# A change to a kernel

A Trainium2 kernel in Tile. Each change is traced through the code before it is run; then its result is given, and at the end why.

## The inputs

The reference program's inputs, by name, type and shape:

~~~text
x: float32 [32, 64, 256]
ctx_2048: float32 [32, 64, 256]
mask_1xSxS2_ff0: float32 [1, 64, 64]
L0_attn_Wq: float32 [256, 256]
L0_attn_Wk: float32 [256, 128]
L0_attn_Wv: float32 [256, 128]
L0_attn_Wo: float32 [256, 256]
L0_attn_lam_q1: float32 [8]
L0_attn_lam_k1: float32 [8]
L0_attn_lam_q2: float32 [8]
L0_attn_lam_k2: float32 [8]
L0_attn_g: float32 [16]
L0_xattn_W: float32 [64, 64]
L0_ffn_select_weight: float32 [8, 256, 8]
L0_ffn_select_mean_diff: float32 [8, 256]
L0_ffn_imp_center: float32 [8]
L0_ffn_imp_slope: float32 [8]
L0_ffn_lora_update: float32 [8, 256, 8]
L0_ffn_lora_degen: float32 [8, 256, 8]
L0_ffn_bias_w: float32 [8, 256]
L0_ffn_debias_w: float32 [8, 256]
L1_attn_A_log: float32 [32]
L1_attn_D: float32 [32]
L1_attn_B_w: float32 [64, 256]
L1_attn_B_b: float32 [64]
L1_attn_C_w: float32 [64, 256]
L1_attn_C_b: float32 [64]
L1_attn_dt_w: float32 [32, 256]
L1_attn_dt_b: float32 [32]
L1_attn_out_w: float32 [256, 256]
L1_attn_out_b: float32 [256]
L1_xattn_Wq: float32 [256, 2048]
L1_xattn_bq: float32 [2048]
L1_xattn_Wk: float32 [256, 512]
L1_xattn_bk: float32 [512]
L1_xattn_Wv: float32 [256, 512]
L1_xattn_bv: float32 [512]
L1_xattn_Wo: float32 [2048, 256]
L1_xattn_qn_w: float32 [128]
L1_xattn_kn_w: float32 [128]
L1_ffn_Wg: float32 [8, 256, 256]
L1_ffn_Wu: float32 [8, 256, 256]
L1_ffn_Wd: float32 [8, 256, 256]
L1_ffn_Ga: float32 [2, 256, 64]
L1_ffn_Gb: float32 [2, 64, 256]
L1_ffn_Ua: float32 [2, 256, 64]
L1_ffn_Ub: float32 [2, 64, 256]
L1_ffn_Da: float32 [2, 256, 64]
L1_ffn_Db: float32 [2, 64, 256]
L1_ffn_Wr: float32 [256, 8]
L1_ffn_temperature: float32 [1]
~~~

## The kernel

This version passes the check below. Parts that the changes do not touch are left out, as marked.

~~~python
import math
from contextlib import ExitStack
import numpy as np
import concourse.bass as bass
import concourse.tile as tile
from concourse import mybir
from concourse._compat import with_exitstack
F32 = mybir.dt.float32
F32R = mybir.dt.float32r
BF16 = mybir.dt.bfloat16
AF = mybir.ActivationFunctionType
ALU = mybir.AluOpType
AX = mybir.AxisListType
PSUM = bass.MemoryType.PSUM
P = 128
NT = 16
E = 256
FMAX = float(np.finfo(np.float32).max)
LN_EPS = 1e-5
RMS_EPS = 1e-6
LAMBDA_INIT = 0.8 - 0.6 * math.exp(-0.3 * 12)
SELU_L = 1.0507009873554804934193349852946
SELU_A = 1.6732632423543772848170429916717
ZC = 1.0 / math.e
ZL = 0.5 - math.log(4.0 / 3.0)
ZU = 0.5
def shape_constants():
# ... lines 28 to 37 left out
    for n, t in (("rotc", c8), ("rots", s8)):
        full = np.concatenate([np.tile(t * sc, (1, 32)), np.tile(t, (1, 16))], 1)
# ... lines 40 to 61 left out
    c["desc8"] = np.tile(np.arange(8, 0, -1, dtype=f), (P, 1))
    c["hsel"] = np.tile((np.arange(32)[None, :] == np.arange(4)[:, None]).astype(f).reshape(1, 128), (P, 1))
    return c
CONST_COLS = {k: v.shape[1] for k, v in shape_constants().items()}
CONST_OFF = {}
# ... lines 67 to 70 left out
CONST_N = _o
def const_array():
    return np.concatenate(list(shape_constants().values()), 1)
def f32(ap):
    return ap.bitcast(F32)
class Ctx:
    pass
class Banks:
    def __init__(self, k, st, name, **bufs):
        self.pool = st.enter_context(k.tc.tile_pool(name=name, bufs=1, space=PSUM, reuse_waits="tile"))
        self.bufs = bufs
    def tile(self, shape, dt, tag, name):
        return self.pool.tile(shape, dt, tag=tag, name=name, bufs=self.bufs[tag])
def bcast(ap, axis, n):
    a = ap.unsqueeze(axis)
    s = list(a.shape)
    s[axis] = n
    return a.broadcast_to(s)
def mm3(nc, ps, terms):
    ops = []
    for lh, ll, rh, rl in terms:
        ops += [(lh, rh), (lh, rl), (ll, rh)]
    n = len(ops)
    for i, (l, r) in enumerate(ops):
        nc.tensor.matmul(ps, lhsT=l, rhs=r, start=i == 0, stop=i == n - 1)
def mm1(nc, ps, terms):
    n = len(terms)
    for i, (l, r) in enumerate(terms):
        nc.tensor.matmul(ps, lhsT=l, rhs=r, start=i == 0, stop=i == n - 1)
def const_tile(k, pool, name, dtype=F32):
    nc = k.nc
    n = CONST_COLS[name]
    t = pool.tile([P, n], F32, name=f"c_{name}")
    nc.sync.dma_start(t, k.a["consts"][:, CONST_OFF[name] : CONST_OFF[name] + n])
    if dtype is F32:
        return t
    r = pool.tile([P, n], F32R, name=f"r_{name}")
    nc.vector.tensor_copy(r, t)
    return r
def split_weight(k, pool, src, name, eng=None):
    nc = k.nc
    hi = pool.tile(list(src.shape), F32R, name=f"{name}_hi")
    lo = pool.tile(list(src.shape), F32R, name=f"{name}_lo")
    nc.scalar.copy(hi, src)
    (eng or nc.gpsimd).tensor_tensor(lo, src, f32(hi), ALU.subtract)
    return hi, lo
def stage(k, shape, name):
    return k.stage.tile(shape, F32, tag="stage", name=name)
def bcast_row(k, pool, ap1d, n, name):
    t = pool.tile([P, n], F32, name=name)
    k.nc.sync.dma_start(t, ap1d.partition_broadcast(P))
    return t
def layernorm(k, pool, t, bufs=8, tag="xn"):
    nc = k.nc
    xt = k.x[:, t, :]
    st = pool.tile([P, 6], F32, tag="ln_st", name="ln_st", bufs=3)
    mv = pool.tile([P, 2], F32, tag="ln_mv", name="ln_mv", bufs=3)
    rs = pool.tile([P, 2], F32, tag="ln_rs", name="ln_rs", bufs=3)
    nc.vector.bn_stats(st, xt)
    nc.vector.bn_aggr(mv, st)
    nc.scalar.activation(rs[:, 0:1], mv[:, 1:2], AF.Ln, bias=k.ln_eps)
    nc.scalar.activation(rs[:, 1:2], rs[:, 0:1], AF.Exp, scale=-0.5)
    xn = pool.tile([P, E], F32, tag=tag, name=tag, bufs=bufs)
    nc.vector.tensor_scalar(xn, xt, mv[:, 0:1], rs[:, 1:2], ALU.subtract, ALU.mult)
    return xn
def transpose2(k, xn):
    nc = k.nc
    ps = k.ps.tile([P, 2, P], F32, tag="b1", name="xT_ps")
    for c in range(2):
        nc.tensor.transpose(ps[:, c, :], xn[:, c * P : (c + 1) * P], k.ident)
    return ps
def split_psum(k, pool, ps, shape, tag, bufs=3):
    nc = k.nc
    hi = pool.tile(shape, F32R, tag=f"{tag}h", name=f"{tag}h", bufs=bufs)
    lo = pool.tile(shape, F32R, tag=f"{tag}l", name=f"{tag}l", bufs=bufs)
    nc.scalar.copy(hi, ps)
    nc.vector.tensor_tensor(lo, ps, f32(hi), ALU.subtract)
    return hi, lo
def idle(n):
    for _ in range(n):
        yield
def drive(makers, every, ahead=None):
    todo, active, step = list(makers), [], 0
    while todo or active:
        if todo and step % every == 0:
            active.append(todo.pop(0)())
        step += 1
        for g in list(active):
            try:
                next(g)
            except StopIteration:
                active.remove(g)
        if ahead is not None:
            next(ahead, None)
    if ahead is not None:
        for _ in ahead:
            pass
def load_x(k, ts):
    xin = k.a["x"].rearrange("(t b) s e -> t (b s) e", b=2)
    for t in ts:
        k.nc.sync.dma_start(k.x[:, t, :], xin[t])
def l0_attn(k, ahead=None):
    nc, a = k.nc, k.a
    with ExitStack() as st:
        cp = st.enter_context(k.tc.tile_pool(name="a_c", bufs=1, reuse_waits="tile"))
        wp = st.enter_context(k.tc.tile_pool(name="a_w", bufs=3, reuse_waits="tile"))
        k.ps = Banks(k, st, "a_p", b1=2, s=2, p=2, av=1)
        wqkv = cp.tile([P, 2, 512], F32, name="wqkv")
# ... lines 179 to 185 left out
        cap = const_tile(k, cp, "cap")
        load_x(k, range(2, NT))
        wo = cp.tile([P, 2, E], F32, name="wo0")
        nc.sync.dma_start(wo, a["L0_attn_Wo"].rearrange("(c p) n -> p c n", p=P))
        gcol = cp.tile([P, 1], F32, name="gcol")
# ... lines 191 to 194 left out
        pr = cp.tile([P, 2, 8], F32, name="lam_pr")
        nc.vector.tensor_tensor(pr[:, 0, :], lq[0], lq[1], ALU.mult)
        nc.vector.tensor_tensor(pr[:, 1, :], lq[2], lq[3], ALU.mult)
        ls = cp.tile([P, 2], F32, name="lam_s")
        nc.vector.tensor_reduce(ls, pr, AX.X, ALU.add)
        nc.scalar.activation(ls, ls, AF.Exp)
        nlam = cp.tile([P, 1], F32, name="nlam")
# ... lines 202 to 204 left out
        for i in range(4):
            v = cp.tile([P, 2, 8, 34], F32, name=f"vbd{i}")
# ... lines 207 to 210 left out
        def tile_gen(t):
# ... lines 212 to 216 left out
            qkv = k.ps.tile([P, 512], F32, tag="b1", name="qkv")
# ... lines 218 to 225 left out
            t1 = wp.tile([P, 384], F32, tag="a_t1", name="a_t1")
            t2 = wp.tile([P, 384], F32, tag="a_t2", name="a_t2")
# ... lines 228 to 233 left out
            qk = wp.tile([P, 384], F32, tag="a_qk", name="a_qk")
# ... lines 235 to 242 left out
            tps = k.ps.tile([P, 3, P], F32, tag="b1", name="qkT_ps")
            for j in range(3):
                nc.tensor.transpose(tps[:, j, :], qk[:, j * P : j * P + P], k.ident)
            qT = wp.tile([P, 2, 2, 64], F32, tag="a_qT", name="a_qT")
            kT = wp.tile([P, P], F32, tag="a_kT", name="a_kT")
# ... lines 248 to 250 left out
            for b in range(2):
                kbd = wp.tile([P, 16, 64], F32, tag="a_kbd", name="a_kbd", bufs=3)
# ... lines 253 to 259 left out
            def scores(b):
                s1 = wp.tile([P, 16, 64], F32, tag="a_s1", name="a_s1", bufs=3)
                for n in range(2):
                    hs = slice(8 * n, 8 * n + 8)
                    sps = k.ps.tile([P, 8, 64], F32, tag="s", name="a_s")
                    nc.tensor.matmul(
                        sps, lhsT=qT[:, b].rearrange("p j s -> p (j s)"), rhs=kbds[b][:, hs, :], start=True, stop=True
                    )
                    nc.vector.scalar_tensor_tensor(s1[:, hs, :], sps, -FMAX, bcast(cap, 1, 8), ALU.max, ALU.min)
                mx = wp.tile([P, 16], F32, tag="a_mx", name="a_mx", bufs=3)
                nc.vector.tensor_reduce(mx, s1, AX.X, ALU.max)
                nc.gpsimd.tensor_tensor(s1, s1, bcast(mx, 2, 64), ALU.subtract)
                nc.scalar.activation(s1, s1, AF.Exp)
                s1s[b] = s1
            def values(b):
                s1 = s1s[b]
                pT = wp.tile([P, 8, P], F32, tag="a_pTs", name="a_pTs")
                for n in range(2):
                    pps = k.ps.tile([P, 4, P], F32, tag="p", name="a_pT")
                    for m in range(4):
                        i = 8 * n + 2 * m
                        nc.tensor.transpose(pps[:, m, :], s1[:, i : i + 2, :].rearrange("p i s -> p (i s)"), k.ident)
                    nc.scalar.copy(pT[:, 4 * n : 4 * n + 4, :], pps)
                for m in range(8):
                    for j in range(2):
                        nc.tensor.matmul(
                            av[64 * b : 64 * b + 64, j, 34 * m : 34 * m + 34],
                            lhsT=pT[:, m, 64 * j : 64 * j + 64],
                            rhs=vbd[:, b, m, :],
                            start=True,
                            stop=True,
                        )
# ... lines 292 to 294 left out
            av = k.ps.tile([P, 2, 512], F32, tag="av", name="a_av")
# ... lines 296 to 298 left out
            avv = av[:, :, 0:272].rearrange("p j (i d) -> p j i d", d=17)
            rc = wp.tile([P, 2, 16], F32, tag="a_rc", name="a_rc")
            nc.vector.reciprocal(rc, avv[:, :, :, 16])
            nc.vector.tensor_scalar(rc[:, 1, :], rc[:, 1, :], nlam, None, ALU.mult)
            o0 = wp.tile([P, 16, 16], F32, tag="a_o0", name="a_o0")
            o1 = wp.tile([P, 16, 16], F32, tag="a_o1", name="a_o1")
            nc.vector.tensor_tensor(o0, avv[:, 0, :, 0:16], bcast(rc[:, 0, :], 2, 16), ALU.mult)
            nc.vector.tensor_tensor(o1, avv[:, 1, :, 0:16], bcast(rc[:, 1, :], 2, 16), ALU.mult)
            nc.gpsimd.tensor_tensor(o0, o0, o1, ALU.add)
            nc.scalar.activation(o1, o0, AF.Square)
            ss = wp.tile([P, 16], F32, tag="a_ss", name="a_ss")
            nc.vector.tensor_reduce(ss, o1, AX.X, ALU.add)
            nc.scalar.activation(ss, ss, AF.Ln, bias=k.rms_eps, scale=1.0 / 16)
            nc.scalar.activation(ss, ss, AF.Exp, scale=-0.5)
            nc.gpsimd.tensor_tensor(o0, o0, bcast(ss, 2, 16), ALU.mult)
            yield
            ops = transpose2(k, o0.rearrange("p i d -> p (i d)"))
            oT = wp.tile([P, 2, P], F32, tag="a_oT", name="a_oT")
            nc.scalar.copy(oT, ops)
            yield
            yps = k.ps.tile([P, E], F32, tag="b1", name="a_y")
            mm1(nc, yps, [(oT[:, c, :], wo[:, c, :]) for c in range(2)])
            nc.vector.tensor_tensor(k.x[:, t, :], k.x[:, t, :], yps, ALU.add)
        drive([lambda t=t: tile_gen(t) for t in range(NT)], 1, ahead)
def xattn0_setup(k, cp):
    nc, a = k.nc, k.a
    c = k.xc = Ctx()
    c.kops, c.vops, c.zs = [], [], []
    yield from idle(4)
    for i in range(3):
        kop = cp.tile([P, 4, 4, E], F32R, name=f"kop{i}")
        for g in range(4):
            nc.gpsimd.memset(f32(kop[:, g]), 0.0)
            yield
        for h in range(4):
            nc.gpsimd.memset(f32(kop[32 * h : 32 * h + 32, :, h, :]), 1.0)
            yield
        c.kops.append(kop)
    for i in range(2):
        v = cp.tile([P, 2, 2, 4, 2, 32], F32, name=f"vop{i}")
        nc.gpsimd.memset(v, 0.0)
        for j in range(2):
            nc.gpsimd.memset(v[:, :, :, :, j, 16 + j : 17 + j], 1.0)
        c.vops.append(v)
        yield
        z = cp.tile([P, 2, 16, 32], BF16, name=f"zm{i}")
        nc.gpsimd.memset(z, 0.0)
        c.zs.append(z)
        yield
    c.selx = const_tile(k, cp, "selx", F32R)
    c.idb = cp.tile([P, P], BF16, name="x_idb")
    nc.vector.tensor_copy(c.idb, k.ident)
    c.bsel = const_tile(k, cp, "bsel")
    yield
    w64 = cp.tile([64, 64], F32, name="w64")
    nc.sync.dma_start(w64, a["L0_xattn_W"])
    wsp = cp.tile([64, 4, 32], F32, name="wsp")
    nc.gpsimd.memset(wsp, 0.0)
    nc.vector.tensor_copy(wsp[:, :, 0:16], w64.rearrange("o (g c) -> o g c", c=16))
    wps = k.ps.tile([P, 64], F32, tag="b1", name="x_wps")
    nc.tensor.transpose(wps, wsp.rearrange("o g c -> o (g c)"), k.ident[0:64, 0:64])
    c.wT = cp.tile([P, 64], F32, name="x_wT")
    nc.vector.tensor_copy(c.wT, wps)
def l0_xattn(k, ahead=None):
    nc, a = k.nc, k.a
    ctx = a["ctx_2048"]
    c_ = k.xc
    with ExitStack() as st:
        wp = st.enter_context(k.tc.tile_pool(name="x_w", bufs=2, reuse_waits="tile"))
        k.ps = Banks(k, st, "x_p", s=5, b1=2, y=1)
        dp = st.enter_context(k.tc.tile_pool(name="x_d", bufs=1, space=bass.MemoryType.DRAM))
        def tile_gen(t):
            craw = wp.tile([P, E], F32, tag="x_craw", name="x_craw", bufs=5)
            nc.sync.dma_start(craw, ctx[2 * t : 2 * t + 2].rearrange("b c n -> (b c) n"))
            xn = layernorm(k, wp, t)
            yield from idle(8)
            ch = wp.tile([P, E], F32R, tag="x_ch", name="x_ch")
            cl = wp.tile([P, E], F32R, tag="x_cl", name="x_cl")
            nc.scalar.copy(ch, craw)
            nc.gpsimd.tensor_tensor(cl, craw, f32(ch), ALU.subtract)
            scr = dp.tile([16, 3, 8, E], F32, tag="x_scr", name="x_scr", bufs=3)
            for r, src in enumerate((ch, cl, ch)):
                nc.sync.dma_start(scr[:, r], f32(src))
            xs = wp.tile([P, 2, E], F32R, tag="x_xs", name="x_xs", bufs=4)
# ... lines 383 to 393 left out
            qop = wp.tile([P, 4, E], F32R, tag="x_qop", name="x_qop", bufs=3)
            for gg in range(2):
                yield
                qp = k.ps.tile([P, 2, E], F32, tag="b1", name="x_q")
# ... lines 398 to 403 left out
            mneg = wp.tile([P, 2, 16], F32, tag="x_mneg", name="x_mneg")
            for g in range(4):
                for qc in range(2):
                    for n in range(2):
                        sps = k.ps.tile([P, 2, E], F32, tag="s", name="x_s")
# ... lines 409 to 419 left out
            mr = wp.tile([P, 2, 2, 16], F32, tag="x_mr", name="x_mr")
# ... lines 421 to 424 left out
            qom = wp.tile([P, 4, E], F32R, tag="x_qom", name="x_qom")
            yield from idle(2)
            cps = k.ps.tile([P, 2, P], F32, tag="b1", name="xT_ps")
# ... lines 428 to 436 left out
            for gg in range(2):
                zp = k.ps.tile([P, 2, E], F32, tag="b1", name="x_z")
# ... lines 439 to 451 left out
            for b in range(2):
                yps = k.ps.tile([P, E], F32, tag="y", name="x_y")
                for kc in range(2):
                    pT = wp.tile([P, 8, E], F32, tag="x_pT", name="x_pT", bufs=3)
                    for hg in range(2):
                        g = 2 * b + hg
                        for n in range(2):
                            sps = k.ps.tile([P, 2, E], F32, tag="s", name="x_st")
# ... lines 460 to 480 left out
                ys = wp.tile([P, E], F32, tag="x_ys", name="x_ys", bufs=4)
                nc.vector.tensor_copy(ys, yps)
                yss.append(ys)
            for b in range(2):
                yield
                ys = yss[b]
                rps = k.ps.tile([P, E], F32, tag="b1", name="x_r")
                nc.tensor.matmul(rps, lhsT=c_.bsel, rhs=ys, start=True, stop=True)
                rs = wp.tile([P, E], F32, tag="x_rs", name="x_rs")
# ... lines 490 to 493 left out
            ups = k.ps.tile([P, E], F32, tag="b1", name="x_u")
            for b in range(2):
                nc.tensor.matmul(ups[64 * b : 64 * b + 64, :], lhsT=c_.wT, rhs=yss[b], start=True, stop=True)
            mn = wp.tile([P, E], F32, tag="x_mn", name="x_mn")
            rl = wp.tile([P, E], F32, tag="x_rl", name="x_rl")
# ... lines 499 to 506 left out
        drive([lambda t=t: tile_gen(t) for t in range(NT)], 8, ahead)
def ffn0_setup(k, cp):
    nc, a = k.nc, k.a
    desc8 = const_tile(k, cp, "desc8")
    slope = bcast_row(k, cp, a["L0_ffn_imp_slope"], 8, "slope")
    center = bcast_row(k, cp, a["L0_ffn_imp_center"], 8, "center")
    w = cp.tile([P, 2, 136], F32, name="f_w0")
    prod = cp.tile([P, 2, 136], F32, name="f_prod")
    dg = cp.tile([P, 2, 64], F32, name="f_dg")
    yield
    for c in range(2):
        for dst, n in ((w[:, c, 0:64], "select_weight"), (w[:, c, 64:128], "lora_update"), (dg[:, c, :], "lora_degen")):
            nc.sync.dma_start(
                dst.rearrange("p (n s) -> p n s", s=8),
                a[f"L0_ffn_{n}"][:, c * P : c * P + P, :].rearrange("n p s -> p n s"),
            )
    md = stage(k, [8, 2, E], "f_md")
    nc.sync.dma_start(md[:, 0, :], a["L0_ffn_select_mean_diff"])
    nc.sync.dma_start(md[:, 1, :], a["L0_ffn_debias_w"])
    yield
    mps = k.ps.tile([P, 2, 2, 8], F32, tag="b1", name="f_mps")
    for i in range(2):
        for c in range(2):
            nc.tensor.transpose(mps[:, i, c, :], md[:, i, c * P : c * P + P], k.ident[0:8, 0:8])
    mT = cp.tile([P, 2, 2, 8], F32, name="f_mT")
    nc.vector.tensor_copy(mT, mps)
    nc.vector.tensor_copy(w[:, :, 128:136], mT[:, 0])
    yield
    for c in range(2):
        for i in range(2):
            nc.vector.tensor_tensor(
                prod[:, c, 64 * i : 64 * i + 64].rearrange("p (n s) -> p n s", s=8),
                w[:, c, 64 * i : 64 * i + 64].rearrange("p (n s) -> p n s", s=8),
                bcast(mT[:, i, c, :], 2, 8),
                ALU.mult,
            )
        nc.vector.tensor_tensor(prod[:, c, 128:136], mT[:, 0, c, :], mT[:, 0, c, :], ALU.mult)
    ones = cp.tile([P, P], F32, name="f_ones")
    nc.gpsimd.memset(ones, 1.0)
    yield
    ops = k.ps.tile([P, 136], F32, tag="b1", name="f_ops")
    mm1(nc, ops, [(ones, prod[:, c, :]) for c in range(2)])
    off = cp.tile([P, 136], F32, name="f_off")
    nc.vector.tensor_copy(off, ops)
    yield
    dps = k.ps.tile([64, 2, P], F32, tag="b1", name="f_dps")
    yield
    for c in range(2):
        nc.tensor.transpose(dps[:, c, :], dg[:, c, :], k.ident)
    dw = cp.tile([72, E], F32, name="f_dw")
    nc.vector.tensor_copy(dw[0:64, :], dps.rearrange("p c n -> p (c n)"))
    nc.sync.dma_start(dw[64:72, :], a["L0_ffn_bias_w"])
    k.fc = (w, off, center, slope, desc8, dw)
def ffn0(k, wp):
    nc = k.nc
    w, off, center, slope, desc8, dw = k.fc
    def tile_gen(t):
        xn = layernorm(k, wp, t, bufs=6, tag="f_xn")
        yield
        xps = transpose2(k, xn)
        xT = wp.tile([P, 2, P], F32, tag="f_xT", name="f_xT")
        nc.scalar.copy(xT, xps)
        yield
        pj = k.ps.tile([P, 136], F32, tag="b1", name="f_pj")
        mm1(nc, pj, [(xT[:, c, :], w[:, c, :]) for c in range(2)])
        junk = wp.tile([P, E], F32, tag="f_junk", name="f_junk")
        sm = wp.tile([P, 4], F32, tag="f_sm", name="f_sm")
        nc.scalar.activation(junk, xn, AF.Square, accum_out=sm[:, 0:1])
        tq = wp.tile([P, 8, 8], F32, tag="f_tq", name="f_tq")
        nc.vector.tensor_tensor(tq.rearrange("p n s -> p (n s)"), pj[:, 0:64], off[:, 0:64], ALU.subtract)
        nc.vector.tensor_tensor(tq, tq, tq, ALU.mult)
        s8 = wp.tile([P, 6, 8], F32, tag="f_s8", name="f_s8")
        nc.vector.tensor_reduce(s8[:, 0, :], tq, AX.X, ALU.add)
        nc.vector.scalar_tensor_tensor(s8[:, 1, :], pj[:, 128:136], -2.0, off[:, 128:136], ALU.mult, ALU.add)
        nc.vector.tensor_scalar(s8[:, 1, :], s8[:, 1, :], sm[:, 0:1], None, ALU.add)
        nc.vector.reciprocal(s8[:, 2, :], s8[:, 1, :])
        nc.vector.tensor_tensor(s8[:, 0, :], s8[:, 0, :], s8[:, 2, :], ALU.mult)
        nc.vector.tensor_tensor(s8[:, 0, :], s8[:, 0, :], center, ALU.subtract)
        nc.vector.tensor_tensor(s8[:, 0, :], s8[:, 0, :], slope, ALU.mult)
        nc.vector.tensor_scalar(s8[:, 0, :], s8[:, 0, :], -1.0, 87.0, ALU.mult, ALU.min)
        nc.scalar.activation(s8[:, 0, :], s8[:, 0, :], AF.Exp)
        nc.vector.tensor_scalar(s8[:, 0, :], s8[:, 0, :], 1.0, None, ALU.add)
        nc.vector.tensor_reduce(sm[:, 1:2], s8[:, 0, :], AX.X, ALU.min)
        nc.vector.reciprocal(sm[:, 2:3], sm[:, 1:2])
        nc.vector.scalar_tensor_tensor(s8[:, 3, :], s8[:, 0, :], sm[:, 1:2], desc8, ALU.is_equal, ALU.mult)
        nc.vector.tensor_reduce(sm[:, 1:2], s8[:, 3, :], AX.X, ALU.max)
        qt = wp.tile([P, 72], F32, tag="f_qt", name="f_qt")
        nc.vector.tensor_scalar(qt[:, 64:72], s8[:, 3, :], sm[:, 1:2], sm[:, 2:3], ALU.is_equal, ALU.mult)
        nc.vector.tensor_tensor(qt[:, 0:64], pj[:, 64:128], off[:, 64:128], ALU.subtract)
        q3 = qt[:, 0:64].rearrange("p (n h) -> p n h", h=8)
        nc.vector.tensor_tensor(q3, q3, bcast(qt[:, 64:72], 2, 8), ALU.mult)
        yield
        qps = k.ps.tile([72, P], F32, tag="b1", name="f_qps")
        nc.tensor.transpose(qps, qt, k.ident)
        qT = wp.tile([72, P], F32, tag="f_qT", name="f_qT")
        nc.scalar.copy(qT, qps)
        yield
        yps = k.ps.tile([P, E], F32, tag="b1", name="f_y")
        nc.tensor.matmul(yps, lhsT=qT, rhs=dw, start=True, stop=True)
        nc.vector.tensor_scalar(sm[:, 3:4], sm[:, 2:3], -1.0, 1.0, ALU.mult, ALU.add)
        nc.vector.scalar_tensor_tensor(junk, xn, sm[:, 3:4], k.x[:, t, :], ALU.mult, ALU.add)
        nc.vector.tensor_tensor(k.x[:, t, :], junk, yps, ALU.add)
    return tile_gen
def ssd_setup(k, cp):
    nc, a = k.nc, k.a
    U = const_tile(k, cp, "U")
    T = const_tile(k, cp, "T", F32R)
    wbc = cp.tile([P, 2, 160], F32, name="s_wbc")
    wout = cp.tile([P, 2, E], F32, name="s_wout")
# ... lines 616 to 623 left out
    for c in range(2):
        p1 = k.ps.tile([P, 160], F32, tag="b1", name="s_p1")
# ... lines 626 to 628 left out
        p2 = k.ps.tile([P, E], F32, tag="b1", name="s_p2")
# ... lines 630 to 633 left out
    bcb = cp.tile([64, 2], F32, name="s_bcb")
# ... lines 635 to 644 left out
    for i in range(3):
        xb = cp.tile([P, 32, 32], F32, name=f"xbd{i}")
# ... lines 647 to 649 left out
def ssd(k, wp):
    nc = k.nc
    wbc, wout, bcb, U, T, dtb, outb, an, dr, xbds = k.sc
    def tile_gen(t):
# ... lines 654 to 656 left out
        xT = wp.tile([P, 2, P], F32, tag="s_xT", name="s_xT", bufs=3)
        nc.scalar.copy(xT, xps)
        yield
        bc = k.ps.tile([64, 2, P], F32, tag="b1", name="s_bc")
        for i in range(2):
            mm1(nc, bc[:, i, :], [(wbc[:, c, 64 * i : 64 * i + 64], xT[:, c, :]) for c in range(2)])
        bct = wp.tile([64, 2, P], F32, tag="s_bct", name="s_bct", bufs=2)
# ... lines 664 to 666 left out
        dps = k.ps.tile([P, 96], F32, tag="b1", name="s_dps")
# ... lines 668 to 671 left out
        cbm = wp.tile([P, 64], F32, tag="s_cbm", name="s_cbm", bufs=6)
        nc.vector.tensor_tensor(cbm, dps[:, 32:96], U, ALU.mult)
        dt = wp.tile([P, 4, 32], F32, tag="s_dt", name="s_dt", bufs=6)
# ... lines 675 to 681 left out
        dAr = wp.tile([P, 2, 32], F32R, tag="s_dAr", name="s_dAr", bufs=6)
# ... lines 683 to 691 left out
        for hh in range(2):
            dl = [
                wp.tile([P, 16, 64], F32R, tag=f"s_dl{i}", name=f"s_dl{i}", bufs=3) for i in range(2)
# ... lines 695 to 702 left out
        for hh in range(2):
            dl = dls[hh]
            em = wp.tile([P, 16, 64], F32, tag="s_em", name="s_em", bufs=3)
            for n in range(2):
                hs = slice(8 * n, 8 * n + 8)
                aps = k.ps.tile([P, 8, 64], F32, tag="arg", name="s_arg")
# ... lines 709 to 713 left out
        yr = k.ps.tile([P, 8, 64], F32, tag="yr", name="s_yr")
# ... lines 715 to 728 left out
        ys = wp.tile([P, 8, 64], F32, tag="s_ys", name="s_ys", bufs=2)
        nc.scalar.copy(ys, yr)
        yn = k.ps.tile([P, 8, 4, 8], F32, tag="yn", name="s_yn")
# ... lines 732 to 737 left out
        y1 = wp.tile([P, E], F32, tag="s_y1", name="s_y1")
# ... lines 739 to 744 left out
        oT = wp.tile([P, 2, P], F32, tag="s_oT", name="s_oT", bufs=2)
        nc.scalar.copy(oT, ops)
        yield
        ops2 = k.ps.tile([P, E], F32, tag="b1", name="s_o")
        mm1(nc, ops2, [(oT[:, c, :], wout[:, c, :]) for c in range(2)])
        nc.vector.tensor_tensor(k.x[:, t, :], k.x[:, t, :], ops2, ALU.add)
    return tile_gen
def ffn0_ssd_setup(k, cp):
    yield from ffn0_setup(k, cp)
    yield
    yield from ssd_setup(k, cp)
def ffn0_ssd(k, ahead=None):
    with ExitStack() as st:
        wf = st.enter_context(k.tc.tile_pool(name="f_w", bufs=2, reuse_waits="tile"))
        ws = st.enter_context(k.tc.tile_pool(name="s_w", bufs=3, reuse_waits="tile"))
        k.ps = Banks(k, st, "s_p", b1=4, arg=2, yr=1, yn=1)
        f, s = ffn0(k, wf), ssd(k, ws)
        def tile_gen(t):
            yield from f(t)
            yield
            yield from s(t)
        drive([lambda t=t: tile_gen(t) for t in range(NT)], 1, ahead)
def l1_xattn_setup(k, cp):
    nc, a = k.nc, k.a
    c = k.cc = Ctx()
    yield from idle(3)
    def load_split(name, ap, n_c, n, step):
        hi = cp.tile([P, n_c, n], F32R, name=f"{name}h")
        lo = cp.tile([P, n_c, n], F32R, name=f"{name}l")
        for i in range(0, n_c):
            for j in range(0, n, step):
                s = stage(k, [P, step], "c_stage")
                nc.sync.dma_start(s, ap[i * P : i * P + P, j : j + step])
                nc.scalar.copy(hi[:, i, j : j + step], s)
                nc.gpsimd.tensor_tensor(lo[:, i, j : j + step], s, f32(hi[:, i, j : j + step]), ALU.subtract)
                yield
        setattr(c, name, (hi, lo))
    yield from load_split("wk", a["L1_xattn_Wk"], 2, 512, 512)
    yield from load_split("wv", a["L1_xattn_Wv"], 2, 512, 512)
    yield from load_split("wq", a["L1_xattn_Wq"], 2, 2048, 512)
    c.hsel = const_tile(k, cp, "hsel").rearrange("p (g m) -> p g m", m=32)
    c.ones = cp.tile([P, P], F32, name="c_ones")
    nc.gpsimd.memset(c.ones, 1.0)
    c.bq = cp.tile([P, 16], F32, name="c_bq")
    nc.sync.dma_start(c.bq, a["L1_xattn_bq"].rearrange("(h p) -> p h", p=P))
    c.bk = cp.tile([P, 4], F32, name="c_bk")
    nc.sync.dma_start(c.bk, a["L1_xattn_bk"].rearrange("(h p) -> p h", p=P))
    c.bv = bcast_row(k, cp, a["L1_xattn_bv"], 512, "c_bv")
    wqk = c.wqk = cp.tile([P, 2], F32, name="c_wqk")
    nc.sync.dma_start(wqk[:, 0:1], a["L1_xattn_qn_w"].unsqueeze(1))
    nc.sync.dma_start(wqk[:, 1:2], a["L1_xattn_kn_w"].unsqueeze(1))
    nc.vector.tensor_scalar(wqk[:, 0:1], wqk[:, 0:1], wqk[:, 1:2], 1.0 / math.sqrt(128.0), ALU.mult, ALU.mult)
    c.mask = cp.tile([P, 64], F32, name="c_mask")
    for b in range(2):
        nc.sync.dma_start(c.mask[64 * b : 64 * b + 64, :], a["mask_1xSxS2_ff0"][0])
    yield
    yield from load_split("wo", a["L1_xattn_Wo"], 16, E, E)
def l1_xattn(k, ahead=None):
    nc, a = k.nc, k.a
    ctx = a["ctx_2048"]
    c = k.cc
    hsel, ones, bq, bk, bv, wqk, mask = c.hsel, c.ones, c.bq, c.bk, c.bv, c.wqk, c.mask
    (wkh, wkl), (wvh, wvl), (wqh, wql), (woh, wol) = c.wk, c.wv, c.wq, c.wo
    with ExitStack() as st:
        wp = st.enter_context(k.tc.tile_pool(name="c_w", bufs=2, reuse_waits="tile"))
        k.ps = Banks(k, st, "c_p", b1=2, s=2, o=2, y=1, q=1)
        def pair_gen(u):
            craws, xns = [], []
            for i in range(2):
                t = 2 * u + i
                craw = wp.tile([P, E], F32, tag="c_craw", name="c_craw", bufs=2)
                nc.sync.dma_start(craw, ctx[2 * t : 2 * t + 2].rearrange("b c n -> (b c) n"))
                craws.append(craw)
                xns.append(layernorm(k, wp, t, bufs=2))
                yield from idle(8)
            yield from idle(12)
            cps = k.ps.tile([P, 2, E], F32, tag="b1", name="c_cps")
# ... lines 822 to 826 left out
            xps = k.ps.tile([P, 2, E], F32, tag="b1", name="c_xps")
# ... lines 828 to 832 left out
            kT = wp.tile([P, 4, E], F32, tag="c_kT", name="c_kT", bufs=2)
            qT = wp.tile([P, 16, E], F32, tag="c_qT", name="c_qT", bufs=2)
            ssq = wp.tile([P, E], F32, tag="c_ssq", name="c_ssq", bufs=1)
            sps = k.ps.tile([P, E], F32, tag="q", name="c_ssq")
            vs = []
            def key(h):
                kps = k.ps.tile([P, E], F32, tag="b1", name="c_kps")
                w = slice(h * P, h * P + P)
                mm3(nc, kps, [(wkh[:, c, w], wkl[:, c, w], ch[:, c, :], cl[:, c, :]) for c in range(2)])
                sq = wp.tile([P, E], F32, tag="c_ksq", name="c_ksq", bufs=2)
                nc.scalar.activation(kT[:, h, :], kps, AF.Identity, bias=bk[:, h : h + 1])
                nc.scalar.activation(sq, kT[:, h, :], AF.Square)
                return sq
            def key_norm(h, sq):
                rps = k.ps.tile([P, E], F32, tag="b1", name="c_krs")
                nc.tensor.matmul(rps, lhsT=ones, rhs=sq, start=True, stop=True)
                nc.scalar.activation(sq, rps, AF.Ln, bias=k.rms_eps, scale=1.0 / 128)
                nc.scalar.activation(sq, sq, AF.Exp, scale=-0.5)
                nc.vector.scalar_tensor_tensor(kT[:, h, :], kT[:, h, :], wqk[:, 0:1], sq, ALU.mult, ALU.mult)
            def value(i):
                vps = k.ps.tile([P, 512], F32, tag="b1", name="c_vps")
                w = slice(i * P, i * P + P)
                mm3(nc, vps, [(ch[:, c, w], cl[:, c, w], wvh[:, c, :], wvl[:, c, :]) for c in range(2)])
                v = wp.tile([P, 2, 512], F32, tag="c_v", name="c_v", bufs=4)
                nc.vector.tensor_tensor(v[:, 0, :], vps, bv, ALU.add)
                for b in range(2):
                    nc.sync.dma_start(v[64 - 64 * b : 128 - 64 * b, 1, :], v[64 * b : 64 * b + 64, 0, :])
                vs.append(v)
            def square_sum(sqs, hb):
                for g in range(4):
                    nc.tensor.matmul(
                        sps[32 * g : 32 * g + 32, :], lhsT=hsel[:, 2 * (hb % 2) + hb // 2, :], rhs=sqs[g], start=hb == 0, stop=hb == 3,
                        tile_position=(0, 32 * g),
                    )
            sqs = []
            for hb in range(4):
# ... lines 869 to 871 left out
                for g in range(4):
                    h = 4 * g + hb
                    qps = k.ps.tile([P, E], F32, tag="b1", name="c_qps")
# ... lines 875 to 877 left out
                    sq = wp.tile([P, E], F32, tag="c_qsq", name="c_qsq", bufs=5)
# ... lines 879 to 892 left out
            rT = k.ps.tile([P, 2, P], F32, tag="b1", name="c_rT")
            for i in range(2):
                nc.tensor.transpose(rT[:, i, :], ssq[:, i * P : i * P + P], k.ident)
            rs = wp.tile([P, 2, 4, 4], F32, tag="c_rs", name="c_rs", bufs=3)
# ... lines 897 to 902 left out
            for i in range(2):
                s1 = wp.tile([P, 16, 64], F32, tag="c_s1", name="c_s1", bufs=3)
                mx = wp.tile([P, 2, 16], F32, tag="c_mx", name="c_mx", bufs=3)
                s1s.append(s1)
                rsi = rs[:, i].rearrange("p g m -> p (g m)")
                for n in range(2):
                    hs = slice(8 * n, 8 * n + 8)
                    s_ps = k.ps.tile([P, 8, 64], F32, tag="s", name="c_s")
# ... lines 911 to 929 left out
            for i in range(2):
                t = 2 * u + i
                s5 = s1s[i].rearrange("p (m r) s -> p m (r s)", r=2)
                y_ps = k.ps.tile([P, E], F32, tag="y", name="c_y")
                def out_proj(v, oh, ol):
                    n = 0
                    for m in range(4):
                        h = 4 * v + m
                        for l, w in ((oh, woh), (oh, wol), (ol, woh)):
                            nc.tensor.matmul(
                                y_ps, lhsT=l[:, m, :], rhs=w[:, h, :], start=v == 0 and n == 0, stop=v == 3 and n == 11
                            )
                            n += 1
                late = None
                pT = None
                for v in range(4):
                    if v % 2 == 0:
                        p_ps = k.ps.tile([P, 4, P], F32, tag="s", name="c_pT")
                        for m in range(4):
                            nc.tensor.transpose(p_ps[:, m, :], s5[:, 2 * v + m, :], k.ident)
                        pT = wp.tile([P, 4, P], F32, tag="c_pTs", name="c_pTs", bufs=3)
                        nc.scalar.copy(pT, p_ps)
                        yield
                    oh = wp.tile([P, 4, P], F32R, tag="c_oh", name="c_oh", bufs=3)
                    ol = wp.tile([P, 4, P], F32R, tag="c_ol", name="c_ol", bufs=3)
                    o_ps = [k.ps.tile([P, 2, P], F32, tag="o", name="c_o") for r in range(2)]
# ... lines 956 to 979 left out
        drive([lambda u=u: pair_gen(u) for u in range(NT // 2)], 32, ahead)
def l1_ffn(k):
    nc, a = k.nc, k.a
    with ExitStack() as st:
        cp = st.enter_context(k.tc.tile_pool(name="m_c", bufs=1, reuse_waits="tile"))
        wp = st.enter_context(k.tc.tile_pool(name="m_w", bufs=2, reuse_waits="tile"))
        k.ps = Banks(k, st, "m_p", b1=2, gu=4, o=2)
        desc8 = const_tile(k, cp, "desc8")
        wr = cp.tile([P, 2, 8], F32, name="m_wr")
# ... lines 989 to 991 left out
        rt = cp.tile([P, 1], F32, name="m_rt")
        nc.vector.reciprocal(rt, tmp)
        zc = cp.tile([P, 1], F32, name="m_zc")
        nc.gpsimd.memset(zc, -ZC)
        xTh = cp.tile([P, 2, NT * P], F32R, name="m_xTh")
        xTl = cp.tile([P, 2, NT * P], F32R, name="m_xTl")
        lg = k.ps.tile([P, NT, 8], F32, tag="b1", name="m_lg")
        for t in range(NT):
            xn = layernorm(k, wp, t)
            xps = transpose2(k, xn)
            ts_ = slice(t * P, t * P + P)
            nc.scalar.copy(xTh[:, :, ts_], xps)
            nc.vector.tensor_tensor(xTl[:, :, ts_], xps, f32(xTh[:, :, ts_]), ALU.subtract)
            mm3(nc, lg[:, t, :], [(xTh[:, c, ts_], xTl[:, c, ts_], wrh[:, c, :], wrl[:, c, :]) for c in range(2)])
        sh = [P, NT, 8]
        inh = cp.tile(sh, F32, name="m_inh")
        zn = cp.tile(sh, F32, name="m_zn")
        w = cp.tile(sh, F32, name="m_wt")
        fb = cp.tile(sh, F32, name="m_fb")
        ex = cp.tile(sh, F32, name="m_ex")
        fw = cp.tile(sh, F32, name="m_fw")
        s1 = cp.tile([P, NT], F32, name="m_s1")
        s2 = cp.tile([P, NT], F32, name="m_s2")
        V = nc.vector
# ... lines 1016 to 1054 left out
        def load(e):
            parts = {}
            for n in ("Wg", "Wu", "Wd"):
                s = wp.tile([P, 2, E], F32, tag="m_ws", name=f"m_{n}", bufs=3)
                nc.sync.dma_start(s, a[f"L1_ffn_{n}"][e].rearrange("(c p) n -> p c n", p=P))
                if e < 2:
                    an, bn = {"Wg": ("Ga", "Gb"), "Wu": ("Ua", "Ub"), "Wd": ("Da", "Db")}[n]
                    la = wp.tile([P, 2, 64], F32, tag="m_la", name="m_la")
                    lb = wp.tile([64, E], F32, tag="m_lb", name="m_lb")
                    nc.sync.dma_start(la, a[f"L1_ffn_{an}"][e].rearrange("(c p) n -> p c n", p=P))
                    nc.sync.dma_start(lb, a[f"L1_ffn_{bn}"][e])
                    tp = k.ps.tile([64, 2, P], F32, tag="b1", name="m_tp")
                    for c in range(2):
                        nc.tensor.transpose(tp[:, c, :], la[:, c, :], k.ident)
                    laT = wp.tile([64, 2, P], F32, tag="m_laT", name="m_laT")
                    nc.vector.tensor_copy(laT, tp)
                    for c in range(2):
                        lp = k.ps.tile([P, E], F32, tag="b1", name="m_lp")
                        nc.tensor.matmul(lp, lhsT=laT[:, c, :], rhs=lb, start=True, stop=True)
                        nc.vector.tensor_tensor(s[:, c, :], s[:, c, :], lp, ALU.add)
                hi = wp.tile([P, 2, E], F32R, tag=f"m_{n}h", name=f"m_{n}h")
                lo = wp.tile([P, 2, E], F32R, tag=f"m_{n}l", name=f"m_{n}l")
# ... lines 1077 to 1081 left out
        def chunk_gen(e, q):
            if q == 2 and e < 7:
                weights[e + 1] = load(e + 1)
            parts = weights[e]
            qs = slice(q * 512, q * 512 + 512)
            mh, ml = [], []
            for f in range(2):
                fs = slice(f * P, f * P + P)
                gps = k.ps.tile([P, 512], F32, tag="gu", name="m_g")
                ups = k.ps.tile([P, 512], F32, tag="gu", name="m_u")
                for ps, n in ((gps, "Wg"), (ups, "Wu")):
                    h_, l_ = parts[n]
                    mm3(nc, ps, [(h_[:, c, fs], l_[:, c, fs], xTh[:, c, qs], xTl[:, c, qs]) for c in range(2)])
                sg = wp.tile([P, 512], F32, tag="m_sg", name="m_sg", bufs=3)
                nc.scalar.activation(sg, gps, AF.Silu)
                nc.vector.tensor_tensor(sg, sg, ups, ALU.mult)
                h_ = wp.tile([P, 512], F32R, tag=f"m_mh{f}", name=f"m_mh{f}", bufs=3)
                l_ = wp.tile([P, 512], F32R, tag=f"m_ml{f}", name=f"m_ml{f}", bufs=3)
                nc.scalar.copy(h_, sg)
                nc.gpsimd.tensor_tensor(l_, sg, f32(h_), ALU.subtract)
                mh.append(h_)
                ml.append(l_)
                yield
            yield
            for tt in range(4):
                t = 4 * q + tt
                ts_ = slice(tt * P, tt * P + P)
                ops = k.ps.tile([P, E], F32, tag="o", name="m_o")
                dh, dl = parts["Wd"]
                mm3(nc, ops, [(mh[f][:, ts_], ml[f][:, ts_], dh[:, f, :], dl[:, f, :]) for f in range(2)])
                nc.vector.scalar_tensor_tensor(
                    k.x[:, t, :], ops, w[:, t, e : e + 1], k.x[:, t, :], ALU.mult, ALU.add
                )
                if tt == 1:
                    yield
        drive([lambda e=e, q=q: chunk_gen(e, q) for e in range(8) for q in range(4)], 2)
LAYERS = (l0_attn, l0_xattn, ffn0_ssd, l1_xattn, l1_ffn)
def run_layers(k, layers):
    def setup(st, fn, layer, name, side):
        if layer not in layers:
            return None
        pool = st.enter_context(k.tc.tile_pool(name=name, bufs=1, side=side, reuse_waits="tile"))
        return fn(k, pool)
    def run(layer, ahead):
        ready, own[0] = own[0], ahead
        if layer not in layers:
            return
        if ready is not None:
            with ExitStack() as st:
                k.ps = Banks(k, st, layer.__name__ + "_p", b1=2)
                for _ in ready:
                    pass
        layer(k, ahead)
    own = [None]
    with ExitStack() as left:
        with ExitStack() as right:
            ahead = setup(right, xattn0_setup, l0_xattn, "x_c", "right")
            run(l0_attn, ahead)
            k.stage = left.enter_context(k.tc.tile_pool(name="stage", bufs=3, reuse_waits="tile"))
            ahead = setup(left, ffn0_ssd_setup, ffn0_ssd, "s_c", "left")
            run(l0_xattn, ahead)
        right = ExitStack()
        ahead = setup(right, l1_xattn_setup, l1_xattn, "c_c", "right")
        run(ffn0_ssd, ahead)
        run(l1_xattn, None) if ffn0_ssd not in layers else None
    run(l1_xattn, None) if ffn0_ssd in layers else None
    right.close()
    if l1_ffn in layers:
        l1_ffn(k)
@with_exitstack
def tile_decoder(ctx: ExitStack, tc: tile.TileContext, a: dict, out: bass.AP, layers=LAYERS):
# ... lines 1153 to 1155 left out
    gp = ctx.enter_context(tc.tile_pool(name="g", bufs=1))
    k.ident = const_tile(k, gp, "ident")
    k.ln_eps = gp.tile([P, 1], F32, name="ln_eps")
    nc.gpsimd.memset(k.ln_eps, LN_EPS)
    k.rms_eps = gp.tile([P, 1], F32, name="rms_eps")
    nc.gpsimd.memset(k.rms_eps, RMS_EPS)
    nc.scalar.preload_act_table_set("natural_log_exp_and_others")
    k.x = gp.tile([P, NT, E], F32, name="x")
    load_x(k, range(2) if l0_attn in layers else range(NT))
    run_layers(k, layers)
    xout = out.rearrange("(t b) s e -> t (b s) e", b=2)
    for t in range(NT):
        nc.sync.dma_start(xout[t], k.x[:, t, :])
_INS = [
# ... lines 1170 to 1182 left out
def kernel(**inputs):
# ... lines 1184 to 1189 left out
    for n, v in given.items():
        arrays[f"in_{n}_dram"] = v
        a[n] = nc.dram_tensor(f"in_{n}_dram", v.shape, mybir.dt.from_np(v.dtype), kind="ExternalInput").ap()
    out = nc.dram_tensor("out_0_dram", (32, 64, 256), F32, kind="ExternalOutput").ap()
# ... lines 1194 to 1198 left out
~~~

## The check

Each version is built for the chip and then run in the instruction-level simulator with its race detector on. The run must end, and the outputs must be finite and agree with the reference within bounds. A version can fail by a data race, a semaphore race, a deadlock, NaN or inf, wrong values, a read of memory that it has not written, or a refusal by the build. The simulator fills memory that was never written with NaN and refuses most reads of bytes that still belong to an earlier tile. Tile gives a tile its slot at its first write; tiles of one tag take their slots in the order in which the code first writes them, while other ready work may be reordered; a deadlock over slots is found when the kernel is built.

## Change 1, to the kernel above

~~~diff
--- before.py
+++ after.py
@@ -76,11 +76,16 @@
 class Ctx:
     pass
 class Banks:
-    def __init__(self, k, st, name, **bufs):
-        self.pool = st.enter_context(k.tc.tile_pool(name=name, bufs=1, space=PSUM, reuse_waits="tile"))
-        self.bufs = bufs
+    def __init__(self, pool):
+        self.pool = pool
+    def use(self, **banks):
+        self.banks = banks
+        self.turn = dict.fromkeys(banks, 0)
     def tile(self, shape, dt, tag, name):
-        return self.pool.tile(shape, dt, tag=tag, name=name, bufs=self.bufs[tag])
+        b = self.banks[tag]
+        i = b[self.turn[tag] % len(b)]
+        self.turn[tag] += 1
+        return self.pool.tile(shape, dt, tag=f"bank{i}", name=name)
 def bcast(ap, axis, n):
     a = ap.unsqueeze(axis)
     s = list(a.shape)
@@ -149,11 +154,13 @@
 def idle(n):
     for _ in range(n):
         yield
-def drive(makers, every, ahead=None):
-    todo, active, step = list(makers), [], 0
+def every(n, makers, start=0):
+    return [(start + n * i, m) for i, m in enumerate(makers)]
+def drive(todo, ahead=None):
+    todo, active, step = sorted(todo, key=lambda x: x[0]), [], 0
     while todo or active:
-        if todo and step % every == 0:
-            active.append(todo.pop(0)())
+        while todo and todo[0][0] <= step:
+            active.append(todo.pop(0)[1]())
         step += 1
         for g in list(active):
             try:
@@ -174,7 +181,7 @@
     with ExitStack() as st:
         cp = st.enter_context(k.tc.tile_pool(name="a_c", bufs=1, reuse_waits="tile"))
         wp = st.enter_context(k.tc.tile_pool(name="a_w", bufs=3, reuse_waits="tile"))
-        k.ps = Banks(k, st, "a_p", b1=2, s=2, p=2, av=1)
+        k.ps.use(b1=(0, 1), s=(2, 3), p=(4, 5), av0=(6,), av1=(7,))
         wqkv = cp.tile([P, 2, 512], F32, name="wqkv")
         nc.scalar.dma_start(wqkv[:, :, 0:256], a["L0_attn_Wq"].rearrange("(c p) n -> p c n", p=P))
         nc.scalar.dma_start(wqkv[:, :, 256:384], a["L0_attn_Wk"].rearrange("(c p) n -> p c n", p=P))
@@ -283,7 +290,7 @@
                 for m in range(8):
                     for j in range(2):
                         nc.tensor.matmul(
-                            av[64 * b : 64 * b + 64, j, 34 * m : 34 * m + 34],
+                            av[j][64 * b : 64 * b + 64, 34 * m : 34 * m + 34],
                             lhsT=pT[:, m, 64 * j : 64 * j + 64],
                             rhs=vbd[:, b, m, :],
                             start=True,
@@ -292,18 +299,19 @@
             scores(0)
             scores(1)
             yield
-            av = k.ps.tile([P, 2, 512], F32, tag="av", name="a_av")
+            av = [k.ps.tile([P, 272], F32, tag=f"av{j}", name="a_av") for j in range(2)]
             values(0)
             values(1)
             yield
-            avv = av[:, :, 0:272].rearrange("p j (i d) -> p j i d", d=17)
+            avv = [v.rearrange("p (i d) -> p i d", d=17) for v in av]
             rc = wp.tile([P, 2, 16], F32, tag="a_rc", name="a_rc")
-            nc.vector.reciprocal(rc, avv[:, :, :, 16])
+            for j in range(2):
+                nc.vector.reciprocal(rc[:, j, :], avv[j][:, :, 16])
             nc.vector.tensor_scalar(rc[:, 1, :], rc[:, 1, :], nlam, None, ALU.mult)
             o0 = wp.tile([P, 16, 16], F32, tag="a_o0", name="a_o0")
             o1 = wp.tile([P, 16, 16], F32, tag="a_o1", name="a_o1")
-            nc.vector.tensor_tensor(o0, avv[:, 0, :, 0:16], bcast(rc[:, 0, :], 2, 16), ALU.mult)
-            nc.vector.tensor_tensor(o1, avv[:, 1, :, 0:16], bcast(rc[:, 1, :], 2, 16), ALU.mult)
+            nc.vector.tensor_tensor(o0, avv[0][:, :, 0:16], bcast(rc[:, 0, :], 2, 16), ALU.mult)
+            nc.vector.tensor_tensor(o1, avv[1][:, :, 0:16], bcast(rc[:, 1, :], 2, 16), ALU.mult)
             nc.gpsimd.tensor_tensor(o0, o0, o1, ALU.add)
             nc.scalar.activation(o1, o0, AF.Square)
             ss = wp.tile([P, 16], F32, tag="a_ss", name="a_ss")
@@ -319,7 +327,7 @@
             yps = k.ps.tile([P, E], F32, tag="b1", name="a_y")
             mm1(nc, yps, [(oT[:, c, :], wo[:, c, :]) for c in range(2)])
             nc.vector.tensor_tensor(k.x[:, t, :], k.x[:, t, :], yps, ALU.add)
-        drive([lambda t=t: tile_gen(t) for t in range(NT)], 1, ahead)
+        drive(every(1, [lambda t=t: tile_gen(t) for t in range(NT)]), ahead)
 def xattn0_setup(k, cp):
     nc, a = k.nc, k.a
     c = k.xc = Ctx()
@@ -365,7 +373,7 @@
     c_ = k.xc
     with ExitStack() as st:
         wp = st.enter_context(k.tc.tile_pool(name="x_w", bufs=2, reuse_waits="tile"))
-        k.ps = Banks(k, st, "x_p", s=5, b1=2, y=1)
+        k.ps.use(b1=(0, 1), s=(2, 3, 4, 5, 6), y=(7,))
         dp = st.enter_context(k.tc.tile_pool(name="x_d", bufs=1, space=bass.MemoryType.DRAM))
         def tile_gen(t):
             craw = wp.tile([P, E], F32, tag="x_craw", name="x_craw", bufs=5)
@@ -504,7 +512,7 @@
             nc.vector.scalar_tensor_tensor(
                 k.x[:, t, :], mn, -SELU_L * SELU_A, k.x[:, t, :], ALU.add, ALU.add
             )
-        drive([lambda t=t: tile_gen(t) for t in range(NT)], 8, ahead)
+        drive(every(8, [lambda t=t: tile_gen(t) for t in range(NT)]), ahead)
 def ffn0_setup(k, cp):
     nc, a = k.nc, k.a
     desc8 = const_tile(k, cp, "desc8")
@@ -757,13 +765,13 @@
     with ExitStack() as st:
         wf = st.enter_context(k.tc.tile_pool(name="f_w", bufs=2, reuse_waits="tile"))
         ws = st.enter_context(k.tc.tile_pool(name="s_w", bufs=3, reuse_waits="tile"))
-        k.ps = Banks(k, st, "s_p", b1=4, arg=2, yr=1, yn=1)
+        k.ps.use(b1=(0, 1, 6, 7), arg=(2, 3), yr=(4,), yn=(5,))
         f, s = ffn0(k, wf), ssd(k, ws)
         def tile_gen(t):
             yield from f(t)
             yield
             yield from s(t)
-        drive([lambda t=t: tile_gen(t) for t in range(NT)], 1, ahead)
+        drive(every(1, [lambda t=t: tile_gen(t) for t in range(NT)]), ahead)
 def l1_xattn_setup(k, cp):
     nc, a = k.nc, k.a
     c = k.cc = Ctx()
@@ -807,7 +815,7 @@
     (wkh, wkl), (wvh, wvl), (wqh, wql), (woh, wol) = c.wk, c.wv, c.wq, c.wo
     with ExitStack() as st:
         wp = st.enter_context(k.tc.tile_pool(name="c_w", bufs=2, reuse_waits="tile"))
-        k.ps = Banks(k, st, "c_p", b1=2, s=2, o=2, y=1, q=1)
+        k.ps.use(b1=(0, 1), s=(2, 3), o=(4, 5), y=(6,), q=(7,))
         def pair_gen(u):
             craws, xns = [], []
             for i in range(2):
@@ -977,13 +985,13 @@
                 out_proj(*late)
                 yield
                 nc.vector.tensor_tensor(k.x[:, t, :], k.x[:, t, :], y_ps, ALU.add)
-        drive([lambda u=u: pair_gen(u) for u in range(NT // 2)], 32, ahead)
+        drive(every(32, [lambda u=u: pair_gen(u) for u in range(NT // 2)]), ahead)
 def l1_ffn(k):
     nc, a = k.nc, k.a
     with ExitStack() as st:
         cp = st.enter_context(k.tc.tile_pool(name="m_c", bufs=1, reuse_waits="tile"))
         wp = st.enter_context(k.tc.tile_pool(name="m_w", bufs=2, reuse_waits="tile"))
-        k.ps = Banks(k, st, "m_p", b1=2, gu=4, o=2)
+        k.ps.use(b1=(0, 1), gu=(2, 3, 4, 5), o=(6, 7), lg=(7,))
         desc8 = const_tile(k, cp, "desc8")
         wr = cp.tile([P, 2, 8], F32, name="m_wr")
         nc.sync.dma_start(wr, a["L1_ffn_Wr"].rearrange("(c p) n -> p c n", p=P))
@@ -995,7 +1003,7 @@
         nc.gpsimd.memset(zc, -ZC)
         xTh = cp.tile([P, 2, NT * P], F32R, name="m_xTh")
         xTl = cp.tile([P, 2, NT * P], F32R, name="m_xTl")
-        lg = k.ps.tile([P, NT, 8], F32, tag="b1", name="m_lg")
+        lg = k.ps.tile([P, NT, 8], F32, tag="lg", name="m_lg")
         for t in range(NT):
             xn = layernorm(k, wp, t)
             xps = transpose2(k, xn)
@@ -1114,7 +1122,7 @@
                 )
                 if tt == 1:
                     yield
-        drive([lambda e=e, q=q: chunk_gen(e, q) for e in range(8) for q in range(4)], 2)
+        drive(every(2, [lambda e=e, q=q: chunk_gen(e, q) for e in range(8) for q in range(4)]))
 LAYERS = (l0_attn, l0_xattn, ffn0_ssd, l1_xattn, l1_ffn)
 def run_layers(k, layers):
     def setup(st, fn, layer, name, side):
@@ -1127,10 +1135,9 @@
         if layer not in layers:
             return
         if ready is not None:
-            with ExitStack() as st:
-                k.ps = Banks(k, st, layer.__name__ + "_p", b1=2)
-                for _ in ready:
-                    pass
+            k.ps.use(b1=(0, 1))
+            for _ in ready:
+                pass
         layer(k, ahead)
     own = [None]
     with ExitStack() as left:
@@ -1154,6 +1161,7 @@
     k = Ctx()
     k.nc, k.tc, k.a = nc, tc, a
     gp = ctx.enter_context(tc.tile_pool(name="g", bufs=1))
+    k.ps = Banks(ctx.enter_context(tc.tile_pool(name="banks", bufs=1, space=PSUM)))
     k.ident = const_tile(k, gp, "ident")
     k.ln_eps = gp.tile([P, 1], F32, name="ln_eps")
     nc.gpsimd.memset(k.ln_eps, LN_EPS)
~~~

### Trace

1. The hunks in order.
   - `Banks` takes one pool. `use(**banks)` sets a map from tag to bank numbers and zeroes the turns. `tile` picks a bank round-robin and asks for tag `bank{i}` with the pool's `bufs=1`.
   - `every` becomes a function giving `(start, maker)` pairs. `drive` takes such pairs.
   - l0_attn: banks b1 0,1; s 2,3; p 4,5; av0 6; av1 7.
   - l0_attn: `av` becomes a list of two `[P, 272]` tiles, with matmul outputs, reciprocals and products re-indexed.
   - l0_xattn: b1 0,1; s 2 to 6; y 7.
   - ffn0_ssd: b1 0,1,6,7; arg 2,3; yr 4; yn 5.
   - l1_xattn: b1 0,1; s 2,3; o 4,5; y 6; q 7.
   - l1_ffn: b1 0,1; gu 2 to 5; o 6,7; lg 7, with `lg` moved to its own tag.
   - `run` calls `use(b1=(0, 1))` instead of opening a pool. `tile_decoder` opens the pool "banks" without `reuse_waits="tile"`.

2. PSUM space. The tags are bank0 to bank7, one slot each. The largest printed tile is `[P, 512]` or `[P, 8, 64]` F32, 2048 bytes, one bank. The only two-bank tile was the old `av`, 4096 bytes per partition, and it is gone. Eight slots of 2 KiB are 16 KiB, exactly the PSUM size per partition that the Trainium skill's PSUM page gives. No other PSUM pool remains in the printed code. The sum fits.

3. Names. Does each tag exist where it is asked for? The setups print only "b1", and every `use` has it. The attention layer asks for b1, s, p, av0, av1. The others ask for their printed sets, which are the old keyword sets plus `lg`. `k.ps` is set in `tile_decoder` before `run_layers`. The setup generators run no body until their first `next`, by which time the layer or `run` has called `use`. No key is missing.

4. `drive`. Old: a maker starts when `step % every == 0`, so at 0, n, 2n. New: `every(8, ...)` gives 0, 8, 16, up to 120, and `while todo and todo[0][0] <= step` pops one at each. `sorted` has distinct keys. For n=1 tile 15 starts at step 15; for n=32 pair 7 starts at 224; for n=2 chunk 31 starts at 62. `ahead` advances after the active generators as before and is drained at the end. The trace order is unchanged.

5. The `av` split. `values` closes over `av`, assigned before `values(0)`. The write is `av[j][64 * b : 64 * b + 64, 34 * m : 34 * m + 34]`. At m=0 it covers columns 0 to 33, at m=4 136 to 169, at m=7 238 to 271, the last of 272. Partitions are 0 to 63 and 64 to 127. All 272 columns of both tiles are written over b and m. Each matmul has `start=True, stop=True`; a later start clears only written-bits, not data, and nothing accumulates here, so earlier columns keep their values.

6. The `av` reads. `v.rearrange("p (i d) -> p i d", d=17)` gives i=16. `avv[j][:, :, 16]` is `[P, 16]`, matching `rc[:, j, :]`. The two calls write both rows of `rc` before `rc[:, 1, :]` is scaled. Each product has one PSUM input of `[P, 16, 16]` and one SBUF input, which is legal for the Vector engine. The values equal the old ones.

7. Does the single `av` bank pair stall across generators? Tile t writes them in one step and reads them after the next `yield`. Tile t+1 runs one step later and after t in the list, so t's reads precede t+1's first writes in the code. No read of t needs anything from t+1, so banks 6 and 7 pass on without a cycle.

8. Round-robin against free choice. The old b1 let a long-lived tile hold one slot while the rest used the other; now every second call returns to the held bank. Is any b1 tile held while its completion needs a later b1 tile? The plain case was `lg`: written over t=0..15 while each `transpose2` needs b1. Left in b1 it would be on bank 0, transpose t=0 on bank 1, and transpose t=1 on bank 0 again, which waits for `lg`, whose groups need that transpose. The diff gives it bank 7, and the transposes alternate 0, 1. This closes for `lg`.

9. `lg` shares bank 7 with `o`. The `o` tiles go 6, 7, 6, 7 from `chunk_gen`, started by the final `drive`. Its first weighted update needs `w`, computed in lines left out between the router and `load`; those lines stand before the chunks in code. `lg` is first written before any `o`, and its printed writes depend on no `o` tile.

10. Pairs held together. `o_ps = [... for r in range(2)]` makes two adjacent calls, so banks 4 and 5 whichever generator calls, and parity stays even because every printed `o` call is in such a pair. `gps` and `ups` take 2,3 then 4,5. In l1_xattn `sps` (q, bank 7) and `y_ps` (bank 6) live long while b1 and s rotate elsewhere. In l0_xattn `y` on bank 7 is held while s walks 2,3,4,5,6. In ffn0_ssd `yr` and `yn` are outside b1. None of these needs its own bank twice.

11. `dps` in `ffn0_setup` is requested, then `yield`, then written. Other b1 calls may take and first write the same bank in between. A slot is given at the first write, so those go first and `dps` afterwards; their completion does not depend on `dps`. Other printed b1 tiles (`mps`, `ops`, `pj`, `kps`, `rps`, `vps`, `tp`, `lp`) are read before another b1 tile is needed for that read. The readers of `qkv`, `x_q`, `x_z`, `s_p1` are left out and are not guessed at.

12. Layer borders. The old pools closed between layers; now bank 6 passes from `av0` to xattn's `s`, then to b1, to `y`, to `o`. Turns restart at 0, so a first b1 tile may land on a bank just used. It has the same tag `bank0`, hence it waits for the earlier tile's release. Could an engine touch a bank beside another tile's engine? Each bank has one slot, so two live tiles never share it, and the PSUM collision rule in the Trainium skill (two engines on one bank and quadrant) is met by that release wait.

13. `reuse_waits` now has its default on a pool that recycles. The printed code does not say what it selects. The DRAM pool "x_d" also uses the default and recycles `x_scr` 16 times over 3 slots. Accumulation groups on reused banks open with `start=True` in `mm1`, `mm3`, `square_sum` at hb=0 and `out_proj` at v=0, so stale written-bits from a previous layer do not leak in.

14. Weighing. No certain fault was found. The riskiest new access is the router's `lg` beside rotating transposes, closed by `lg=(7,)`; next is the forced rotation of b1, closed for the printed tiles because none needs a second b1 tile before its release. The remaining doubt is a b1 tile in left-out lines, which would fail as a build deadlock. The forecast is a pass.

Verdict before the run: it passes the check (chance of passing: 83 in 100).

### Result

The version passed the check.

## Why change 1 passed

A near version deadlocked:

~~~text
DeadlockException: Deadlock detected!
Tile xT_ps_14721 (needed by I-14722, InstMatmult from kernel.py::145) is waiting for a slot of tag 'bank0' of pool 'banks' (bufs=1); all of that tag's slots are held by m_lg_14691.
Tile m_lb_15107 (needed by I-15109, InstDMACopy from kernel.py::1073) is waiting for a slot of tag 'm_lb' (without tag= or offset=, a tile's tag is its name) of pool 'm_w' (bufs=2); all of that tag's slots are held by m_lb_15065, m_lb_15086.
Tile m_Wg_15241 (needed by I-15242, InstDMACopy from kernel.py::1067) is waiting for a slot of tag 'm_ws' of pool 'm_w' (bufs=3); all of that tag's slots are held by m_Wd_15104, m_Wg_15062, m_Wu_15083.
[cut]
~~~

From that version to this one:

~~~diff
--- before.py
+++ after.py
@@ -992,5 +992,5 @@
         cp = st.enter_context(k.tc.tile_pool(name="m_c", bufs=1, reuse_waits="tile"))
         wp = st.enter_context(k.tc.tile_pool(name="m_w", bufs=2, reuse_waits="tile"))
-        k.ps.use(b1=(0, 1), gu=(2, 3, 4, 5), o=(6, 7))
+        k.ps.use(b1=(0, 1), gu=(2, 3, 4, 5), o=(6, 7), lg=(7,))
         desc8 = const_tile(k, cp, "desc8")
         wr = cp.tile([P, 2, 8], F32, name="m_wr")
@@ -1004,5 +1004,5 @@
         xTh = cp.tile([P, 2, NT * P], F32R, name="m_xTh")
         xTl = cp.tile([P, 2, NT * P], F32R, name="m_xTl")
-        lg = k.ps.tile([P, NT, 8], F32, tag="b1", name="m_lg")
+        lg = k.ps.tile([P, NT, 8], F32, tag="lg", name="m_lg")
         for t in range(NT):
             xn = layernorm(k, wp, t)
~~~

The place most easily broken was the router in `l1_ffn`. `lg` gets writes from `mm3` on all 16 trips, and each trip first needs a `transpose2` tile from `b1`.

The old `Banks` gave `b1` two interchangeable slots: `lg` held one and every transpose reused the other. The new `tile` fixes the bank by turn, and each `bank{i}` has one slot, so every second `b1` request returns to the same bank.

The near version kept `lg` in `b1`, on bank 0. The transpose for t=0 takes bank 1, and the one for t=1 asks for bank 0. `lg` cannot be released before its remaining groups, and those need that transpose. The message names this pair: `xT_ps_14721` waits for a slot of `bank0`, held by `m_lg_14691`. That it is trip t=1 is likely, from the rotation. The waits on `m_lb` and `m_ws` are likely later work stuck behind it.

Here `lg=(7,)` with `tag="lg"` puts the tile on bank 7, and the transposes alternate between banks 0 and 1. Bank 7 is also in `o=(6, 7)`, but `m_o` tiles come only from `chunk_gen`, after the router loop. The one-slot rule comes from the code and the message.

On a chip. No chip run of this version is shown, and a pass in the simulator leaves that open.

The trace in hindsight. The forecast was right. Step 8 decided it: it derived the cycle that the near version's message shows, with `lg` on bank 0 and the t=1 transpose waiting for it. Step 9 closed the sharing of bank 7 with `o`.

One claim is false, in step 13: "recycles `x_scr` 16 times over 3 slots". There are 16 such tiles, but `x_d` is a DRAM pool, so they show nothing about slot reuse in PSUM.

Step 11 left open the readers of `qkv`, `x_q`, `x_z` and `s_p1`, which are in left-out lines. Step 9 rested partly on unprinted lines between the router and `load`, and step 13 on what the default of `reuse_waits` does. The pass settles for this build and run that none of these deadlocks or races.

To carry over. When a shared tag with several slots becomes a fixed rotation over one-slot banks, look for a tile that stays live while later tiles of the same tag must be produced for it, and check that it has a bank outside that rotation for that time.
